# A change to a kernel

A Trainium2 kernel in Tile for eight cores. Each change is traced through the code before it is run; then its result is given, and at the end why.

## The inputs

From the reference program:

~~~python
kernel_name = 'mk_macaron_d1_jaxref_r4_be4fd2'
~~~

The reference program's inputs, by name, type and shape, before any split over the cores:

~~~text
L0_attn_x: bfloat16 [2, 4096, 256]
L0_attn_Wq: bfloat16 [256, 256]
L0_attn_Wk: bfloat16 [256, 256]
L0_attn_Wv: bfloat16 [256, 256]
L0_attn_Wb: bfloat16 [256, 4]
L0_attn_conv_q_w: bfloat16 [256, 1, 4]
L0_attn_conv_k_w: bfloat16 [256, 1, 4]
L0_attn_conv_v_w: bfloat16 [256, 1, 4]
L0_attn_rms_w: bfloat16 [64]
L0_attn_Wo: bfloat16 [256, 256]
L0_ffn_gate_w: bfloat16 [256, 8]
L0_ffn_w1: bfloat16 [8, 256, 128]
L0_ffn_w2: bfloat16 [8, 128, 256]
L0_ffn_w3: bfloat16 [8, 256, 128]
~~~

## The kernel

This version passes the check below. Lines that stand in the diff are not repeated here, as marked.

~~~python
import contextlib
import numpy as np
import ml_dtypes
import concourse.bass as bass
import concourse.tile as tile
from concourse import mybir
ACT = mybir.ActivationFunctionType
OP = mybir.AluOpType
AX = mybir.AxisListType
BF = mybir.dt.bfloat16
F32 = mybir.dt.float32
# ... lines 12 to 17 stand in the diff
    p = np.arange(128)[:, None]
    c = np.arange(128)[None, :]
    cols = {}
    parts = []
    off = 0
    def add(name, arr):
        nonlocal off
        cols[name] = (off, arr.shape[1])
        parts.append(arr.astype(np.float32))
        off += arr.shape[1]
    add("ident", (p == c))
    add("negident", -(p == c).astype(np.float32))
    add("upper", (p <= c))
    bd = ((p // 64) == (c // 64))
    add("bd", bd)
    add("negbd", -bd.astype(np.float32))
    c64 = np.arange(64)[None, :]
    for b in LEV:
        blk, e = c64 // b, c64 % b
        col = blk * 2 * b + e
        add("lev%d" % b, -((p // b % 2 == 1) & (p // (2 * b) == col // (2 * b))).astype(np.float32))
    add("ind", ((p // 64) == np.arange(2)[None, :]))
    add("i64", ((p % 64) == c64))
    add("eye16", np.tile(np.eye(16).reshape(1, 256), (128, 1)))
    return cols, np.concatenate(parts, axis=1).astype(ml_dtypes.bfloat16)
def even(ap, b):
    return ap.rearrange("p u (n two b) -> p u n two b", two=2, b=b)[:, :, :, 0, :]
def odd(ap, b):
    return ap.rearrange("p u (n two b) -> p u n two b", two=2, b=b)[:, :, :, 1, :]
def ev1(ap, b):
# ... lines 48 to 63 stand in the diff
def _kernel(tc, ins, out, st):
    nc = tc.nc
    cols, carr = _consts()
    cdram = nc.inline_tensor(carr, name="consts_tab")
    prm = np.zeros((8, 4), np.float32)
    for r in range(8):
        q = r % 4
        prm[r] = [float(q > 0), float(q > 0), float(q > 1), float(q > 2)]
    pdram = nc.inline_tensor(prm, name="core_tab")
    zdram = nc.inline_tensor(np.zeros((1, 4096), ml_dtypes.bfloat16), name="zero_tab")
    const = st.enter_context(tc.tile_pool(name="const", bufs=1))
    big = st.enter_context(tc.tile_pool(name="big", bufs=1))
    wk = st.enter_context(tc.tile_pool(name="wk", bufs=2))
    wk3 = st.enter_context(tc.tile_pool(name="wk3", bufs=3))
    ps = st.enter_context(tc.tile_pool(name="ps", bufs=3, space=bass.MemoryType.PSUM))
    psy = st.enter_context(tc.tile_pool(name="psy", bufs=2, space=bass.MemoryType.PSUM))
    dram = st.enter_context(tc.tile_pool(name="dram", bufs=1, space=bass.MemoryType.DRAM))
    attst = contextlib.ExitStack()
    att = attst.enter_context(tc.tile_pool(name="att", bufs=1))
    flip = [0]
    solo = [False]
    def psf(shape, dt=F32):
# ... lines 86 to 91 stand in the diff
    x_sb = big.tile([128, 8, 256], BF, name="x_sb")
    xv = ins["L0_attn_x"][0].rearrange("(i p) d -> p i d", p=128)
    C = const.tile([128, carr.shape[1]], BF, name="C")
    gate = const.tile([128, 2, 8], BF, name="gate")
    w1 = const.tile([128, 2, 8, 128], BF, name="w1")
    w3 = const.tile([128, 2, 8, 128], BF, name="w3")
    w2 = const.tile([128, 8, 256], BF, name="w2")
    wqkv = const.tile([128, 2, 3, 256], BF, name="wqkv")
    wb = const.tile([128, 2, 4], BF, name="wb")
    wo = const.tile([128, 2, 256], BF, name="wo")
# ... lines 102 to 116 stand in the diff
    for n, nm in enumerate(("q", "k", "v")):
        nc.sync.dma_start(out=cw[:, 2 * n:2 * n + 2, :], in_=ins["L0_attn_conv_%s_w" % nm].rearrange("(k p) o t -> p k (o t)", p=128))
    nc.sync.dma_start(out=wo[:], in_=ins["L0_attn_Wo"].rearrange("(k p) n -> p k n", p=128))
    rv = ins["L0_attn_rms_w"].rearrange("(p o) -> p o", o=1)
    nc.sync.dma_start(out=rw[0:64], in_=rv)
    nc.sync.dma_start(out=rw[64:128], in_=rv)
    pid = nc.gpsimd.partition_id()
    nc.gpsimd.dma_start(out=prmt[:], in_=pdram[bass.ds(pid, 1), :].to_broadcast([128, 4]))
    vpid = nc.vector.partition_id()
    def cst(name):
        o, n = cols[name]
        return C[:, o:o + n]
    ident = cst("ident")
    nhalf = const.tile([128, 16], F32, name="nhalf")
    nc.gpsimd.memset(nhalf[:], -0.5)
    diag = const.tile([128, 6, 4, 128], BF, name="diag")
    wos = const.tile([128, 2, 256], BF, name="wos")
    def gpow(ap, n, a=None):
        i1 = nhalf[:, 0:n]
        if a:
            i1 = i1.rearrange("p (a b) -> p a b", a=a)
        nc.gpsimd.tensor_tensor(out=ap, in0=ap, in1=i1, op=OP.pow)
    x1 = big.tile([128, 8, 256], F32, name="x1")
    qpt = big.tile([128, 8, 2, 128], BF, name="qpt")
    oloc = big.tile([128, 8, 256], BF, name="oloc")
    ssqe = big.tile([128, 8, 4], F32, name="ssqe")
# ... lines 143 to 152 stand in the diff
    Ua = att.tile([128, 8, 4, 128], BF, name="Ua")
    ktok = att.tile([128, 8, 256], BF, name="ktok")
    kvb = att.tile([128, 8, 2, 256], BF, name="kvb")
    WUa = att.tile([128, 8, 2, 256], BF, name="WUa")
    MTa = att.tile([128, 8, 2, 128], BF, name="MTa")
    QeTa = att.tile([128, 8, 2, 128], BF, name="QeTa")
# ... lines 159 to 165 stand in the diff
    nc.sync.dma_start(out=Ua[:].rearrange("p a b c -> p (a b c)"), in_=zrow)
    for t in ybuf.values():
        nc.sync.dma_start(out=t[:].rearrange("p a b -> p (a b)"), in_=zdram[0:1, 0:1024].to_broadcast([128, 1024]))
    def stats(src, t0, nt):
        mv = wk.tile([128, nt, 2], F32, name="mv")
        for i in range(nt):
            bst = wk3.tile([128, 6], F32, name="bst")
            nc.vector.bn_stats(out=bst[:], in_=src[:, t0 + i, :])
            nc.vector.bn_aggr(out=mv[:, i, :], in_=bst[:])
        rstd = wk.tile([128, nt], F32, name="rstd")
        nc.vector.tensor_scalar(out=rstd[:], in0=mv[:, :, 1], scalar1=EPS, scalar2=None, op0=OP.add)
        gpow(rstd[:], nt)
        return mv, rstd
    def norm_T(src, i, mv, rstd, j, dst, sl, pfn, lo=None):
        xn = wk3.tile([128, 256], BF, name="xn")
        nc.vector.tensor_scalar(out=xn[:], in0=src[:, i, :], scalar1=mv[:, j, 0:1], scalar2=rstd[:, j:j + 1], op0=OP.subtract, op1=OP.mult)
        pt = pfn([128, 2, 128], BF)
        for k in range(2):
            nc.tensor.transpose(pt[:, k, :], xn[:, k * 128:(k + 1) * 128], ident)
        nc.scalar.copy(out=dst[:, :, sl], in_=pt[:])
        if lo is not None:
            xf = wk3.tile([128, 256], F32, name="xf")
            nc.vector.tensor_scalar(out=xf[:], in0=src[:, i, :], scalar1=mv[:, j, 0:1], scalar2=rstd[:, j:j + 1], op0=OP.subtract, op1=OP.mult)
            xl = wk3.tile([128, 256], BF, name="xl")
            nc.gpsimd.tensor_tensor(out=xl[:], in0=xf[:], in1=xn[:], op=OP.subtract)
            pl = pfn([128, 2, 128], BF)
            for k in range(2):
                nc.tensor.transpose(pl[:, k, :], xl[:, k * 128:(k + 1) * 128], ident)
            nc.scalar.copy(out=lo[:, :, sl], in_=pl[:])
    def gating(src, t0, nt, exact):
        n = nt * 128
# ... lines 197 to 206 stand in the diff
            for a, xx in enumerate(parts):
                for k in range(2):
                    nc.tensor.matmul(lg[:, i, :], xx[:, k, i * 128:(i + 1) * 128], gate[:, k, :], start=(k == 0 and a == 0),
                                     stop=(k == 1 and a == len(parts) - 1))
        mx = wk.tile([128, nt, 8], F32, name="mx")
        for i in range(nt):
            nc.vector.max(out=mx[:, i, :], in_=lg[:, i, :])
        sh = [128, nt, 8]
        d = wk.tile(sh, F32, name="d")
        nc.vector.tensor_tensor(out=d[:], in0=lg[:], in1=mx[:, :, 0:1].to_broadcast(sh), op=OP.subtract)
        th = wk.tile(sh, F32, name="th")
# ... lines 218 to 224 stand in the diff
        ex = wk.tile(sh, F32, name="ex")
        nc.vector.scalar_tensor_tensor(out=ex[:], in0=th[:], scalar=1.0, in1=den[:], op0=OP.add, op1=OP.mult)
        z = wk.tile([128, nt], F32, name="z")
        nc.vector.tensor_reduce(out=z[:], in_=ex[:], axis=AX.X, op=OP.add)
        nc.vector.reciprocal(out=z[:], in_=z[:])
# ... lines 230 to 237 stand in the diff
        xsl, hl = {}, {}
        def s1(e):
            sb = psf([128, n])
            for i in range(nt):
                nc.tensor.matmul(sb[:, i * 128:(i + 1) * 128], s[:, i, e:e + 1].to_broadcast([128, 128]), ident, start=True, stop=True)
            sbs = wk.tile([128, 1, n], BF, name="sbs")
            nc.scalar.copy(out=sbs[:, 0, :], in_=sb[:])
            xs = wk.tile([128, 2, n], BF, name="xs")
            nc.vector.tensor_tensor(out=xs[:], in0=xT[:], in1=sbs[:].to_broadcast([128, 2, n]), op=OP.mult)
            xsl[e] = xs
        def s2(e):
            xs = xsl.pop(e)
            h1 = psf([128, n])
            h3 = psf([128, n])
            for w, hh in ((w1, h1), (w3, h3)):
                for k in range(2):
                    nc.tensor.matmul(hh[:], w[:, k, e, :], xs[:, k, :], start=(k == 0), stop=(k == 1))
            a = wk.tile([128, n], BF, name="a")
            nc.scalar.activation(out=a[:], in_=h1[:], func=ACT.Silu)
            h = wk3.tile([128, n], BF, name="h")
            nc.vector.tensor_tensor(out=h[:], in0=h3[:], in1=a[:], op=OP.mult)
            hl[e] = h
        def s3(e):
            h = hl.pop(e)
            for i in range(nt):
                nc.tensor.matmul(yb[i // 2][:, i % 2, :], h[:, i * 128:(i + 1) * 128], w2[:, e, :],
                                 start=(e == 0 and i % 2 == 0), stop=(e == 7), skip_group_check=True)
        s1(0)
        for e in range(9):
            if e + 1 < 8:
                s1(e + 1)
            if e < 8:
                s2(e)
            if e >= 1:
# ... lines 272 to 289 stand in the diff
        if j % 3 == 2:
# ... lines 291 to 420 stand in the diff
        Up = Ua[:, 2 * pi:2 * pi + 2].rearrange("p t h c -> p (t h) c")
        for b in LEV:
            nb = 64 // b
            y = ybuf[b, pi % 2]
            py = psa([128, 8, 64])
            for n, (t, h) in enumerate(tl):
# ... lines 427 to 433 stand in the diff
                for n, (t, h) in enumerate(tl):
                    nc.tensor.matmul(pT[:, n, :], Ua[:, t, h, :], ev1(y[:, n, :], b), start=False, stop=True, skip_group_check=True)
                nc.scalar.copy(out=even(Tp, b), in_=pT[:].rearrange("p u (n b) -> p u n b", b=b))
            pU = psa([128, 8, 64])
            if b == 32:
                nc.tensor.matmul(pU[:].rearrange("p u (n b) -> p u n b", b=b), ident, odd(Up, b), start=True, stop=False, skip_group_check=True)
            for n, (t, h) in enumerate(tl):
                nc.tensor.matmul(pU[:, n, :], y[:, n, :], od1(Ua[:, t, h, :], b), start=(b != 32), stop=True, skip_group_check=True)
            pv = pU[:].rearrange("p u (n b) -> p u n b", b=b)
            if b == 16:
                nc.vector.tensor_tensor(out=odd(Up, b), in0=pv, in1=odd(Up, b), op=OP.add)
            elif b == 32:
# ... lines 446 to 452 stand in the diff
        nc.gpsimd.memset(X[0][:], 0.0)
        for pr in range(2):
            nc.gpsimd.tensor_copy(out=X[0][:, pr, 0:128], in_=ident)
    def wu(pi):
        for t in (2 * pi, 2 * pi + 1):
            pw = psa([128, 4, 128])
# ... lines 459 to 465 stand in the diff
            t, pr = 2 * pi + n // 2, n % 2
# ... lines 467 to 473 stand in the diff
            start_chain()
        Xo = X[0]
        Xs[t] = Xo
        px = psa([128, 2, 256])
        Xn = att.tile([128, 2, 256], BF, name="Xc%d" % t)
        for pr in range(2):
            nc.tensor.matmul(px[:, pr, :], MTa[:, t, pr, :], Xo[:, pr, :], start=True, stop=False, skip_group_check=True)
            nc.tensor.matmul(px[:, pr, 128:256], ktok[:, t, pr * 128:(pr + 1) * 128], WUa[:, t, 1, pr * 128:(pr + 1) * 128], start=False, stop=True, skip_group_check=True)
        nc.scalar.copy(out=Xn[:, :, 0:128], in_=px[:, :, 0:128])
        nc.vector.tensor_tensor(out=Xn[:, :, 128:256], in0=px[:, :, 128:256], in1=cst("bd").unsqueeze(1).to_broadcast([128, 2, 128]), op=OP.mult)
        X[0] = Xn
    def qe(pi):
        pq = psa([128, 2, 2, 128])
        for t in (0, 1):
            for hh in range(4):
                h = hh % 2
# ... lines 490 to 496 stand in the diff
        for n in range(2):
            t = 2 * pi + n
            for pr in range(2):
                nc.tensor.matmul(pp[:, n, pr, :], Xs[t][:, pr, 0:128], QeTa[:, t, pr, :], start=True, stop=True)
        for n in range(2):
            t = 2 * pi + n
            for pr in range(2):
                nc.tensor.matmul(po[:, n, pr * 128:(pr + 1) * 128], QeTa[:, t, pr, :], Xs[t][:, pr, 128:256], start=True, stop=False, skip_group_check=True)
                for h in range(2):
                    hh = 2 * pr + h
# ... lines 507 to 532 stand in the diff
        if e == 0:
            nc.vector.tensor_copy(out=cwf[:], in_=cw[:])
            nc.vector.tensor_copy(out=rwf[:], in_=rw[:])
        if 1 <= e <= 8:
            for n in range(3 * (e - 1), 3 * e):
# ... lines 538 to 553 stand in the diff
    for pr in range(2):
# ... lines 555 to 572 stand in the diff
        nc.gpsimd.memset(sbd[:], 0.0)
        cc.wait_inc(recv, inc, acquire=[sall[:]])
    ssel = big.tile([128, 3, 2, 2, 64], BF, name="ssel")
    nc.vector.tensor_copy(out=ssel[:].rearrange("p j a b c -> p j (a b c)"), in_=sall[:, bass.ds((vpid // 4) * 4, 3), :])
    for j in range(3):
        for h in range(2):
            hs = slice(64 * h, 64 * h + 64)
            if j:
                nc.vector.scalar_tensor_tensor(out=ptb[hs, j, :, 64 * h:64 * h + 64], in0=ssel[hs, j, :, 0, :], scalar=prmt[hs, 1 + j:2 + j],
                                               in1=iw[hs, j, :].unsqueeze(1).to_broadcast([64, 2, 64]), op0=OP.mult, op1=OP.add)
            nc.vector.tensor_scalar(out=sbd[hs, j, :, 64 * h:64 * h + 64], in0=ssel[hs, j, :, 1, :], scalar1=prmt[hs, 1 + j:2 + j], scalar2=None, op0=OP.mult)
    S0 = sbd[:, 0]
    for j in (1, 2):
        pz = psa([128, 2, 128])
        for pr in range(2):
            nc.tensor.matmul(pz[:, pr, :], ptb[:, j, pr, :], S0[:, pr, :], start=True, stop=True)
        Sn = wk.tile([128, 2, 128], BF, name="Sn")
        nc.vector.tensor_tensor(out=Sn[:], in0=pz[:], in1=sbd[:, j], op=OP.add)
        S0 = Sn
# ... lines 592 to 600 stand in the diff
            for a in range(m):
# ... lines 602 to 608 stand in the diff
            osq = op_.tile([128, 2, 256], F32, name="osq", bufs=2)
            nc.scalar.activation(out=osq[:, 0:m], in_=o[:, i:i + m], func=ACT.Square)
# ... lines 611 to 617 stand in the diff
            nc.vector.tensor_tensor(out=on[:].rearrange("p (h d) -> p h d", h=4), in0=o[:, i, :].rearrange("p (h d) -> p h d", h=4),
                                    in1=ms[:, i, :].unsqueeze(2).to_broadcast([128, 4, 64]), op=OP.mult)
            pt2 = psa([128, 2, 128], BF)
            for k in range(2):
                nc.tensor.transpose(pt2[:, k, :], on[:, k * 128:(k + 1) * 128], ident)
            oT = op_.tile([128, 2, 128], BF, name="oT", bufs=3)
            nc.scalar.copy(out=oT[:], in_=pt2[:])
            pwo = psa([128, 256])
# ... lines 626 to 644 stand in the diff
~~~

## The check

Each version is built for the chip and then run in the instruction-level simulator with its race detector on. The run must end, and the outputs must be finite and agree with the reference within bounds. A version can fail by a data race, a semaphore race, a deadlock, NaN or inf, wrong values, a read of memory that it has not written, or a refusal by the build. The simulator fills memory that was never written with NaN and refuses most reads of bytes that still belong to an earlier tile. Tile gives a tile its slot at its first write; tiles of one tag take their slots in the order in which the code first writes them, while other ready work may be reordered; a deadlock over slots is found when the kernel is built.

## Change 1, to the kernel above

~~~diff
--- before.py
+++ after.py
@@ -12,6 +12,7 @@
 GROUPS = [list(range(8))]
 EPS = 1e-5
 LEV = (16, 32, 64)
+BL = ((0, 3), (3, 3), (6, 2))
 def input_shard_spec():
     return {"L0_attn_x": ("core_a", ("core_b", "hbm"), None)}
 def _consts():
@@ -48,16 +49,6 @@
     return ap.rearrange("p (n two b) -> p n two b", two=2, b=b)[:, :, 0, :]
 def od1(ap, b):
     return ap.rearrange("p (n two b) -> p n two b", two=2, b=b)[:, :, 1, :]
-def run(*streams):
-    live = [list(x) if isinstance(x, tuple) else [x, 1] for x in streams]
-    while live:
-        for it in list(live):
-            for _ in range(it[1]):
-                try:
-                    next(it[0])
-                except StopIteration:
-                    live.remove(it)
-                    break
 def kernel(tc, ins, outs):
     with contextlib.ExitStack() as st:
         _kernel(tc, ins, outs[0], st)
@@ -86,6 +77,8 @@
         return ps.tile(shape, dt, tag="f", name="mmf")
     def psa(shape, dt=F32):
         flip[0] += 1
+        if solo[0] and flip[0] % 8 < 2:
+            return psy.tile(shape, dt, tag="y", name="y")
         if solo[0] and flip[0] % 2:
             return ps.tile(shape, dt, tag="f", name="mmf")
         return ps.tile(shape, dt, tag="a", name="mma")
@@ -102,15 +95,15 @@
     cw = const.tile([128, 6, 4], BF, name="cw")
     rw = const.tile([128, 1], BF, name="rw")
     prmt = const.tile([128, 4], F32, name="prmt")
-    nc.sync.dma_start(out=x_sb[:, 7:8, :], in_=xv[:, 7:8, :])
+    nc.sync.dma_start(out=x_sb[:, 1:4, :], in_=xv[:, 0:3, :])
+    nc.scalar.dma_start(out=x_sb[:, 0:1, :], in_=xv[:, 7:8, :])
     nc.scalar.dma_start(out=C[:], in_=cdram[:, :])
     nc.sync.dma_start(out=gate[:], in_=ins["L0_ffn_gate_w"].rearrange("(k p) e -> p k e", p=128))
-    nc.sync.dma_start(out=x_sb[:, 0:4, :], in_=xv[:, 0:4, :])
+    nc.sync.dma_start(out=x_sb[:, 4:8, :], in_=xv[:, 3:7, :])
     for k in range(2):
         nc.scalar.dma_start(out=w1[:, k], in_=ins["L0_ffn_w1"][:, k * 128:(k + 1) * 128, :].rearrange("e p h -> p e h"))
         nc.sync.dma_start(out=w3[:, k], in_=ins["L0_ffn_w3"][:, k * 128:(k + 1) * 128, :].rearrange("e p h -> p e h"))
     nc.sync.dma_start(out=w2[:], in_=ins["L0_ffn_w2"].rearrange("e h d -> h e d"))
-    nc.sync.dma_start(out=x_sb[:, 4:7, :], in_=xv[:, 4:7, :])
     for n, nm in enumerate(("Wq", "Wk", "Wv")):
         nc.sync.dma_start(out=wqkv[:, :, n, :], in_=ins["L0_attn_" + nm].rearrange("(k p) n -> p k n", p=128))
     nc.sync.dma_start(out=wb[:], in_=ins["L0_attn_Wb"].rearrange("(k p) n -> p k n", p=128))
@@ -143,10 +136,9 @@
     xnT = att.tile([128, 2, 1024], BF, name="xnT")
     u = att.tile([128, 6, 1027], BF, name="u")
     kT = att.tile([128, 2, 1024], BF, name="kT")
-    vT = att.tile([128, 2, 512], BF, name="vT")
     qT = att.tile([128, 2, 1024], BF, name="qT")
-    qbd = att.tile([128, 2, 2, 512], BF, name="qbd")
-    kbd = att.tile([128, 4, 2, 2, 128], BF, name="kbd")
+    qbd = att.tile([128, 2, 2, 384], BF, name="qbd")
+    kbd = att.tile([128, 3, 2, 2, 128], BF, name="kbd")
     ATa = att.tile([128, 8, 4, 128], BF, name="ATa")
     AQa = att.tile([128, 8, 4, 128], BF, name="AQa")
     Ta = att.tile([128, 8, 4, 128], BF, name="Ta")
@@ -159,7 +151,7 @@
     cbv = att.tile([128, 8, 2, 4], F32, name="cbv")
     ybuf = {(b, n): att.tile([128, 8, 128], BF, name="ybuf%d_%d" % (b, n)) for b in LEV for n in range(2)}
     zrow = zdram[0:1, :].to_broadcast([128, 4096])
-    zhalf = zdram[0:1, 0:2048].to_broadcast([128, 2048])
+    zhalf = zdram[0:1, 0:1536].to_broadcast([128, 1536])
     nc.sync.dma_start(out=qbd[:].rearrange("p a b c -> p (a b c)"), in_=zhalf)
     nc.sync.dma_start(out=kbd[:].rearrange("p i a b c -> p (i a b c)"), in_=zhalf)
     nc.sync.dma_start(out=Ta[:].rearrange("p a b c -> p (a b c)"), in_=zrow)
@@ -197,10 +189,8 @@
         xT = wk.tile([128, 2, n], BF, name="xT")
         xL = att.tile([128, 2, n], BF, name="xL") if exact else None
         mv, rstd = stats(src, t0, nt)
-        yield
         for i in range(nt):
             norm_T(src, t0 + i, mv, rstd, i, xT, slice(i * 128, i * 128 + 128), psf, xL)
-            yield
         lg = psf([128, nt, 8])
         parts = (xT, xL) if exact else (xT,)
         for i in range(nt):
@@ -218,7 +208,6 @@
         nc.scalar.activation(out=th[:], in_=d[:], func=ACT.Tanh, scale=0.5)
         sel = wk.tile(sh, F32, name="sel")
         nc.vector.tensor_tensor(out=sel[:], in0=lg[:], in1=mx[:, :, 1:2].to_broadcast(sh), op=OP.is_ge)
-        yield
         den = wk.tile(sh, F32, name="den")
         nc.vector.tensor_scalar(out=den[:], in0=th[:], scalar1=-1.0, scalar2=1.0, op0=OP.mult, op1=OP.add)
         nc.vector.reciprocal(out=den[:], in_=den[:])
@@ -230,8 +219,8 @@
         nc.vector.tensor_tensor(out=ex[:], in0=ex[:], in1=sel[:], op=OP.mult)
         s = wk.tile(sh, BF, name="s")
         nc.vector.tensor_tensor(out=s[:], in0=ex[:], in1=z[:].unsqueeze(2).to_broadcast(sh), op=OP.mult)
-        yield (xT, s)
-    def experts(src, t0, nt, dst, xT, s, extra=None):
+        return xT, s
+    def experts(src, t0, nt, dst, xT, s, rot=0, extra=None):
         n = nt * 128
         ny = (nt + 1) // 2
         yb = [psy.tile([128, 2, 256], F32, tag="y", name="y") for _ in range(ny)]
@@ -272,18 +261,13 @@
                 s3(e - 1)
             if extra:
                 extra(e)
-            yield
         for j in range(ny):
             m = min(2, nt - 2 * j)
-            nc.vector.scalar_tensor_tensor(out=dst[:, t0 + 2 * j:t0 + 2 * j + m, :], in0=yb[j][:, 0:m, :], scalar=0.5,
-                                           in1=src[:, t0 + 2 * j:t0 + 2 * j + m, :], op0=OP.mult, op1=OP.add)
-        yield
-    def ffn(src, t0, nt, dst, exact, extra=None):
-        r = None
-        for r in gating(src, t0, nt, exact):
-            yield
-        yield from experts(src, t0, nt, dst, r[0], r[1], extra)
-    def proj_j(g, j, lo, hi):
+            d0 = (t0 + 2 * j - rot) % 8
+            for a, n in ((0, m),) if d0 + m <= 8 else ((0, 1), (1, 1)):
+                nc.vector.scalar_tensor_tensor(out=dst[:, (d0 + a) % 8:(d0 + a) % 8 + n, :], in0=yb[j][:, a:a + n, :], scalar=0.5,
+                                               in1=src[:, t0 + 2 * j + a:t0 + 2 * j + a + n, :], op0=OP.mult, op1=OP.add)
+    def proj(j, lo, hi):
         p = psa([128, hi - lo])
         for k in range(2):
             nc.tensor.matmul(p[:], wqkv[:, k, j // 2, (j % 2) * 128:(j % 2) * 128 + 128], xnT[:, k, lo:hi], start=(k == 0), stop=(k == 1))
@@ -291,130 +275,129 @@
             nc.vector.tensor_copy(out=u[:, j, 3 + lo:3 + hi], in_=p[:])
         else:
             nc.scalar.copy(out=u[:, j, 3 + lo:3 + hi], in_=p[:])
+    def conv(j, lo, hi, dst):
+        p = psa([128, hi - lo])
+        for t in range(4):
+            nc.tensor.matmul(p[:], diag[:, j, t, :], u[:, j, lo + t:hi + t], start=(t == 0), stop=(t == 3))
+        nc.scalar.activation(out=dst, in_=p[:], func=ACT.Silu)
     def lnT(t0, nt):
         mv, rstd = stats(x1, t0, nt)
-        yield
         for i in range(nt):
             norm_T(x1, t0 + i, mv, rstd, i, xnT, slice((t0 + i) * 128, (t0 + i + 1) * 128), psa)
-            yield
     hmine = big.tile([128, 6, 3], BF, name="hmine")
     hall = big.tile([128, 8, 18], BF, name="hall")
     def halo():
-        yield from lnT(7, 1)
+        lnT(7, 1)
         p = psa([128, 6, 3])
         for j in range(6):
             for k in range(2):
                 nc.tensor.matmul(p[:, j, :], wqkv[:, k, j // 2, (j % 2) * 128:(j % 2) * 128 + 128], xnT[:, k, 1021:1024], start=(k == 0), stop=(k == 1))
         nc.vector.tensor_copy(out=hmine[:], in_=p[:])
-        yield
         with tc.collective(replica_groups=GROUPS, shared_outs=[hall[:]], sems=1) as cc:
             (recv,) = cc.sems
             inc = cc.remote_dma_broadcast_einops(hall[:], hmine[:].rearrange("p a b -> p (a b)"), remote_sem=recv, repeat="R p f -> S p R f")
             cc.wait_inc(recv, inc, acquire=[hall[:]])
-        yield
     def halo_in():
         nc.vector.tensor_scalar(out=u[:, :, 0:3].unsqueeze(1), in0=hall[:, bass.ds((vpid + 7) % 8, 1), :].rearrange("p o (a b) -> p o a b", a=6),
                                 scalar1=prmt[:, 0:1], scalar2=None, op0=OP.mult)
-    def prep(g):
-        base = 512 * g
-        cs = slice(base, base + 512)
-        yield from lnT(4 * g, 4 - g)
-        for j in range(6):
-            proj_j(g, j, base, base + 512)
-            yield
-        if g == 0:
+    def kv(b):
+        t0, nt = BL[b]
+        lo, hi = t0 * 128, (t0 + nt) * 128
+        n = hi - lo
+        for j in (2, 3, 4, 5):
+            proj(j, lo, hi)
+        if b == 0:
             halo_in()
-        dstt = (qT, qT, kT, kT, vT, vT)
-        sq = att.tile([128, 4, 512], BF, name="sq")
-        for j in (2, 3, 0, 1, 4, 5):
-            p = psa([128, 512])
-            for t in range(4):
-                nc.tensor.matmul(p[:], diag[:, j, t, :], u[:, j, base + t:base + t + 512], start=(t == 0), stop=(t == 3))
-            nc.scalar.activation(out=dstt[j][:, j % 2, cs if j < 4 else slice(0, 512)], in_=p[:], func=ACT.Silu)
-            if j == 3:
-                nc.gpsimd.tensor_tensor(out=sq[:, 2:4, :], in0=kT[:, :, cs], in1=kT[:, :, cs], op=OP.mult)
-            if j == 1:
-                for h in range(2):
-                    nc.gpsimd.tensor_copy(out=qbd[64 * h:64 * h + 64, :, h, :], in_=qT[64 * h:64 * h + 64, :, cs])
-                nc.gpsimd.tensor_tensor(out=sq[:, 0:2, :], in0=qT[:, :, cs], in1=qT[:, :, cs], op=OP.mult)
-            yield
-        ts = slice(4 * g, 4 * g + 4)
-        pss = psa([128, 4, 8])
-        for i in range(4):
+        vT = att.tile([128, 2, n], BF, name="vT", bufs=2)
+        sq = att.tile([128, 2, n], BF, name="sqk")
+        for j in (2, 3):
+            conv(j, lo, hi, kT[:, j - 2, lo:hi])
+        nc.gpsimd.tensor_tensor(out=sq[:], in0=kT[:, :, lo:hi], in1=kT[:, :, lo:hi], op=OP.mult)
+        for j in (4, 5):
+            conv(j, lo, hi, vT[:, j - 4, :])
+        ts = slice(t0, t0 + nt)
+        pss = psa([128, nt, 8])
+        for i in range(nt):
+            for k in range(2):
+                nc.tensor.matmul(pss[:, i, 4:8], xnT[:, k, lo + i * 128:lo + (i + 1) * 128], wb[:, k, :], start=(k == 0), stop=(k == 1))
             for c in range(2):
-                nc.tensor.matmul(pss[:, i, 2 * c:2 * c + 2], sq[:, 2 + c, i * 128:(i + 1) * 128], cst("ind"), start=True, stop=True)
-            for k in range(2):
-                nc.tensor.matmul(pss[:, i, 4:8], xnT[:, k, base + i * 128:base + (i + 1) * 128], wb[:, k, :], start=(k == 0), stop=(k == 1))
-        bt = wk.tile([128, 4, 4], F32, name="bt")
+                nc.tensor.matmul(pss[:, i, 2 * c:2 * c + 2], sq[:, c, i * 128:(i + 1) * 128], cst("ind"), start=True, stop=True)
+        bt = wk.tile([128, nt, 4], F32, name="bt")
         nc.scalar.activation(out=bt[:], in_=pss[:, :, 4:8], func=ACT.Tanh, scale=0.5)
-        rk = wk.tile([128, 4, 4], F32, name="rk")
+        rk = wk.tile([128, nt, 4], F32, name="rk")
         nc.vector.tensor_copy(out=rk[:], in_=pss[:, :, 0:4])
-        gpow(rk[:], 16, 4)
+        gpow(rk[:], 4 * nt, nt)
         nc.vector.tensor_scalar(out=bt[:], in0=bt[:], scalar1=0.5, scalar2=0.5, op0=OP.mult, op1=OP.add)
         nc.vector.tensor_tensor(out=cbv[:, ts, 1, :], in0=bt[:], in1=rk[:], op=OP.mult)
         nc.vector.tensor_tensor(out=cbv[:, ts, 0, :], in0=cbv[:, ts, 1, :], in1=rk[:], op=OP.mult)
-        yield
-        for i in range(4 * g, 4 * g + 4):
+        for i in range(t0, t0 + nt):
             tk = slice(i * 128, (i + 1) * 128)
             pt = psa([128, 2, 256], BF)
             for k in range(2):
                 nc.tensor.transpose(pt[:, 0, k * 128:(k + 1) * 128], kT[:, k, tk], ident)
-                nc.tensor.transpose(pt[:, 1, k * 128:(k + 1) * 128], vT[:, k, (i % 4) * 128:(i % 4 + 1) * 128], ident)
+                nc.tensor.transpose(pt[:, 1, k * 128:(k + 1) * 128], vT[:, k, (i - t0) * 128:(i - t0 + 1) * 128], ident)
             nc.scalar.copy(out=ktok[:, i, :], in_=pt[:, 0, :])
             nc.vector.tensor_tensor(out=kvb[:, i].rearrange("p n (h d) -> p (n h) d", h=4), in0=pt[:].rearrange("p n (h d) -> p (n h) d", h=4),
                                     in1=cbv[:, i].rearrange("p n h -> p (n h)").unsqueeze(2).to_broadcast([128, 8, 64]), op=OP.mult)
-            yield
             pk = psa([128, 2, 128], BF)
             for k in range(2):
                 nc.tensor.transpose(pk[:, k, :], kvb[:, i, 0, k * 128:(k + 1) * 128], ident)
-            nc.scalar.copy(out=kbd[0:64, i % 4, :, 0, :], in_=pk[0:64])
-            nc.vector.tensor_copy(out=kbd[64:128, i % 4, :, 1, :], in_=pk[64:128])
-            yield
+            nc.scalar.copy(out=kbd[0:64, i - t0, :, 0, :], in_=pk[0:64])
+            nc.vector.tensor_copy(out=kbd[64:128, i - t0, :, 1, :], in_=pk[64:128])
             pa = psa([128, 4, 128])
             for pr in range(2):
-                nc.tensor.matmul(pa[:, 2 * pr:2 * pr + 2, :], kT[:, pr, tk], kbd[:, i % 4, pr], start=True, stop=True)
+                nc.tensor.matmul(pa[:, 2 * pr:2 * pr + 2, :], kT[:, pr, tk], kbd[:, i - t0, pr], start=True, stop=True)
             nc.scalar.copy(out=ATa[:, i], in_=pa[:])
-            yield
-        d1 = dram.tile([128, 256], BF, name="d1_%d" % g)
+    def inv(b, eng):
+        t0, nt = BL[b]
+        np_ = nt * 32
+        d1 = dram.tile([np_, 256], BF, name="d1_%d" % b)
         d1v = d1[:].rearrange("(u k) (e c) -> k e u c", k=8, e=16)
         for k in range(8):
             ks = slice(16 * k, 16 * k + 16)
-            nc.sync.dma_start(out=d1v[k], in_=ATa[ks, 4 * g:4 * g + 4, :, ks].rearrange("e t h c -> e (t h) c"))
-        BT = att.tile([128, 16, 16], BF, name="BT")
+            nc.sync.dma_start(out=d1v[k], in_=ATa[ks, t0:t0 + nt, :, ks].rearrange("e t h c -> e (t h) c"))
+        BT = att.tile([np_, 16, 16], BF, name="BT%d" % (b % 2))
         nc.sync.dma_start(out=BT[:].rearrange("p e c -> p (e c)"), in_=d1[:])
-        yield
-        for i in range(4 * g, 4 * g + 4):
-            tk = slice(i * 128, (i + 1) * 128)
-            pb = psa([128, 4, 128])
-            for pr in range(2):
-                nc.tensor.matmul(pb[:, 2 * pr:2 * pr + 2, :], kT[:, pr, tk], qbd[:, pr, :, (i % 4) * 128:(i % 4 + 1) * 128], start=True, stop=True)
-            nc.vector.tensor_tensor(out=AQa[:, i], in0=pb[:], in1=cst("upper").unsqueeze(1).to_broadcast([128, 4, 128]), op=OP.mult)
-            yield
-        psq = psa([128, 4, 4])
-        for i in range(4):
-            for c in range(2):
-                nc.tensor.matmul(psq[:, i, 2 * c:2 * c + 2], sq[:, c, i * 128:(i + 1) * 128], cst("ind"), start=True, stop=True)
-        nc.vector.tensor_scalar(out=ssqe[:, ts, :], in0=psq[:], scalar1=64.0 * EPS, scalar2=None, op0=OP.mult)
-        yield
-        Tm = att.tile([128, 16, 16], F32, name="Tm")
-        nc.gpsimd.tensor_copy(out=Tm[:].rearrange("p a b -> p (a b)"), in_=cst("eye16"))
-        tmp = att.tile([128, 16, 16], F32, name="tmpm")
+        Tm = att.tile([np_, 16, 16], F32, name="Tm%d" % (b % 2))
+        nc.gpsimd.tensor_copy(out=Tm[:].rearrange("p a b -> p (a b)"), in_=cst("eye16")[0:np_])
+        tmp = att.tile([np_, 16, 16], F32, name="tmpm%d" % (b % 2))
         for j in range(15):
-            sh = [128, 15 - j, j + 1]
-            nc.gpsimd.tensor_tensor(out=tmp[:, j + 1:16, 0:j + 1], in0=BT[:, j, j + 1:16].unsqueeze(2).to_broadcast(sh),
-                                    in1=Tm[:, j, 0:j + 1].unsqueeze(1).to_broadcast(sh), op=OP.mult)
-            nc.gpsimd.tensor_tensor(out=Tm[:, j + 1:16, 0:j + 1], in0=Tm[:, j + 1:16, 0:j + 1], in1=tmp[:, j + 1:16, 0:j + 1], op=OP.subtract)
-        TU = att.tile([128, 2, 16, 16], BF, name="TU")
-        nc.gpsimd.tensor_copy(out=TU[:, 0], in_=Tm[:])
-        nc.gpsimd.tensor_copy(out=TU[:, 1], in_=Tm[:].rearrange("p a b -> p b a"))
-        d2 = dram.tile([128, 2, 256], BF, name="d2_%d" % g)
+            sh = [np_, 15 - j, j + 1]
+            eng.tensor_tensor(out=tmp[:, j + 1:16, 0:j + 1], in0=BT[:, j, j + 1:16].unsqueeze(2).to_broadcast(sh),
+                              in1=Tm[:, j, 0:j + 1].unsqueeze(1).to_broadcast(sh), op=OP.mult)
+            eng.tensor_tensor(out=Tm[:, j + 1:16, 0:j + 1], in0=Tm[:, j + 1:16, 0:j + 1], in1=tmp[:, j + 1:16, 0:j + 1], op=OP.subtract)
+        TU = att.tile([np_, 2, 16, 16], BF, name="TU%d" % (b % 2))
+        eng.tensor_copy(out=TU[:, 0], in_=Tm[:])
+        eng.tensor_copy(out=TU[:, 1], in_=Tm[:].rearrange("p a b -> p b a"))
+        d2 = dram.tile([np_, 2, 256], BF, name="d2_%d" % b)
         nc.sync.dma_start(out=d2[:], in_=TU[:].rearrange("p w a b -> p w (a b)"))
         d2v = d2[:].rearrange("(u k) w (r c) -> w k r u c", k=8, r=16)
         for k in range(8):
             ks = slice(16 * k, 16 * k + 16)
             for w, dst in ((0, Ta), (1, Ua)):
-                nc.sync.dma_start(out=dst[ks, 4 * g:4 * g + 4, :, ks].rearrange("e t h c -> e (t h) c"), in_=d2v[w, k])
-        yield
+                nc.sync.dma_start(out=dst[ks, t0:t0 + nt, :, ks].rearrange("e t h c -> e (t h) c"), in_=d2v[w, k])
+    def qpath(b):
+        t0, nt = BL[b]
+        lo, hi = t0 * 128, (t0 + nt) * 128
+        n = hi - lo
+        for j in (0, 1):
+            proj(j, lo, hi)
+        sq = att.tile([128, 2, n], BF, name="sqq")
+        for j in (0, 1):
+            conv(j, lo, hi, qT[:, j, lo:hi])
+        for h in range(2):
+            nc.gpsimd.tensor_copy(out=qbd[64 * h:64 * h + 64, :, h, 0:n], in_=qT[64 * h:64 * h + 64, :, lo:hi])
+        nc.gpsimd.tensor_tensor(out=sq[:], in0=qT[:, :, lo:hi], in1=qT[:, :, lo:hi], op=OP.mult)
+        for i in range(t0, t0 + nt):
+            pb = psa([128, 4, 128])
+            for pr in range(2):
+                nc.tensor.matmul(pb[:, 2 * pr:2 * pr + 2, :], kT[:, pr, i * 128:(i + 1) * 128], qbd[:, pr, :, (i - t0) * 128:(i - t0 + 1) * 128], start=True, stop=True)
+            nc.vector.tensor_tensor(out=AQa[:, i], in0=pb[:], in1=cst("upper").unsqueeze(1).to_broadcast([128, 4, 128]), op=OP.mult)
+        psq = psa([128, nt, 4])
+        for i in range(nt):
+            for c in range(2):
+                nc.tensor.matmul(psq[:, i, 2 * c:2 * c + 2], sq[:, c, i * 128:(i + 1) * 128], cst("ind"), start=True, stop=True)
+        nc.vector.tensor_scalar(out=ssqe[:, t0:t0 + nt, :], in0=psq[:], scalar1=64.0 * EPS, scalar2=None, op0=OP.mult)
     def levels(pi):
         tl = [(t, h) for t in (2 * pi, 2 * pi + 1) for h in range(4)]
         Tp = Ta[:, 2 * pi:2 * pi + 2].rearrange("p t h c -> p (t h) c")
@@ -427,7 +410,6 @@
                 nc.tensor.matmul(py[:, n, :], ATa[:, t, h, :], ev1(Ta[:, t, h, :], b), start=True, stop=True)
             nc.vector.tensor_tensor(out=even(y[:], b), in0=py[:].rearrange("p u (n b) -> p u n b", b=b),
                                     in1=cst("lev%d" % b).rearrange("p (n b) -> p n b", b=b).unsqueeze(1).to_broadcast([128, 8, nb, b]), op=OP.mult)
-            yield
             if b < 64:
                 pT = psa([128, 8, 64])
                 nc.tensor.matmul(pT[:].rearrange("p u (n b) -> p u n b", b=b), ident, even(Tp, b), start=True, stop=False, skip_group_check=True)
@@ -446,7 +428,6 @@
                 nc.scalar.copy(out=odd(Up, b), in_=pv)
             else:
                 nc.scalar.copy(out=Up[0:64, :, 64:128], in_=pU[0:64])
-            yield
     X = [None]
     def start_chain():
         X[0] = wk.tile([128, 2, 256], BF, name="X")
@@ -459,7 +440,6 @@
             for h in range(4):
                 nc.tensor.matmul(pw[:, h, :], Ua[:, t, h, :], kvb[:, t, :, h * 64:(h + 1) * 64], start=True, stop=True)
             nc.scalar.copy(out=WUa[:, t].rearrange("p w (h d) -> p h w d", h=4), in_=pw[:].rearrange("p h (w d) -> p h w d", w=2))
-            yield
         pm = psa([128, 4, 128])
         nc.tensor.matmul(pm[:], ident, cst("negident").unsqueeze(1).to_broadcast([128, 4, 128]), start=True, stop=False, skip_group_check=True)
         for n in range(4):
@@ -467,7 +447,6 @@
             nc.tensor.matmul(pm[:, n, :], WUa[:, t, 0, pr * 128:(pr + 1) * 128], ktok[:, t, pr * 128:(pr + 1) * 128], start=False, stop=True, skip_group_check=True)
         nc.vector.tensor_tensor(out=MTa[:, 2 * pi:2 * pi + 2].rearrange("p t a b -> p (t a) b"), in0=pm[:],
                                 in1=cst("negbd").unsqueeze(1).to_broadcast([128, 4, 128]), op=OP.mult)
-        yield
     Xs = {}
     def chain(t):
         if X[0] is None:
@@ -490,7 +469,6 @@
                 nc.tensor.matmul(pq[64 * h:64 * h + 64, t, hh // 2, :], WUa[:, 2 * pi + t, 0, hh * 64:(hh + 1) * 64], AQa[:, 2 * pi + t, hh, :], start=True, stop=True)
         nc.vector.tensor_tensor(out=QeTa[:, 2 * pi:2 * pi + 2], in0=qT[:, :, 256 * pi:256 * pi + 256].rearrange("p a (t c) -> p t a c", t=2),
                                 in1=pq[:], op=OP.subtract)
-        yield
     def outs_(pi):
         pp = psa([128, 2, 2, 128])
         po = psa([128, 2, 256])
@@ -507,26 +485,6 @@
                     nc.tensor.matmul(po[:, n, hh * 64:(hh + 1) * 64], AQa[:, t, hh, :], WUa[:, t, 1, hh * 64:(hh + 1) * 64], start=False, stop=True, skip_group_check=True)
         nc.scalar.copy(out=qpt[:, 2 * pi:2 * pi + 2], in_=pp[:])
         nc.vector.tensor_copy(out=oloc[:, 2 * pi:2 * pi + 2, :], in_=po[:])
-        yield
-    def lv(g):
-        a, b = levels(2 * g), levels(2 * g + 1)
-        for _ in range(6):
-            next(a, None)
-            next(b, None)
-            yield
-        next(a, None)
-        next(b, None)
-    def post(g):
-        for pi in (2 * g, 2 * g + 1):
-            yield from wu(pi)
-            for t in (2 * pi, 2 * pi + 1):
-                chain(t)
-                yield
-    def late(g):
-        for pi in (2 * g, 2 * g + 1):
-            yield from qe(pi)
-        for pi in (2 * g, 2 * g + 1):
-            yield from outs_(pi)
     cwf = const.tile([128, 6, 4], F32, name="cwf")
     rwf = const.tile([128, 1], F32, name="rwf")
     def weights_prep(e):
@@ -538,16 +496,41 @@
                 nc.vector.tensor_scalar(out=diag[:, n // 4, n % 4, :], in0=ident, scalar1=cwf[:, n // 4, n % 4:n % 4 + 1], scalar2=None, op0=OP.mult)
         if e == 8:
             nc.vector.tensor_scalar(out=wos[:], in0=wo[:], scalar1=rwf[:], scalar2=None, op0=OP.mult)
-    run(ffn(x_sb, 7, 1, x1, True))
-    run(ffn(x_sb, 0, 4, x1, True, weights_prep), halo())
-    run(ffn(x_sb, 4, 3, x1, True), (prep(0), 3))
+    ga = gating(x_sb, 0, 4, True)
+    gb = gating(x_sb, 4, 4, True)
+    experts(x_sb, 0, 4, x1, *ga, rot=1, extra=weights_prep)
+    halo()
+    experts(x_sb, 4, 4, x1, *gb, rot=1)
+    lnT(0, 3)
+    kv(0)
+    inv(0, nc.gpsimd)
     solo[0] = True
-    run(prep(1), lv(0))
-    def first():
-        yield from post(0)
-        yield from late(0)
-    run(lv(1), first())
-    run(post(1))
+    lnT(3, 4)
+    kv(1)
+    inv(1, nc.gpsimd)
+    kv(2)
+    inv(2, nc.vector)
+    levels(0)
+    wu(0)
+    chain(0)
+    chain(1)
+    levels(1)
+    levels(2)
+    levels(3)
+    wu(1)
+    chain(2)
+    chain(3)
+    wu(2)
+    chain(4)
+    chain(5)
+    wu(3)
+    chain(6)
+    chain(7)
+    for b in range(3):
+        qpath(b)
+    for pi in range(4):
+        qe(pi)
+        outs_(pi)
     smine = big.tile([128, 2, 2, 64], BF, name="smine")
     Xl = X[0]
     ptp = psa([128, 2, 128], BF)
@@ -555,18 +538,18 @@
         nc.tensor.transpose(ptp[:, pr, :], Xl[:, pr, 0:128], ident)
     for h in range(2):
         hs = slice(64 * h, 64 * h + 64)
-        nc.vector.tensor_copy(out=smine[hs, :, 0, :], in_=ptp[hs, :, 64 * h:64 * h + 64])
+        mark = nc.vector.tensor_copy(out=smine[hs, :, 0, :], in_=ptp[hs, :, 64 * h:64 * h + 64])
         nc.scalar.copy(out=smine[hs, :, 1, :], in_=Xl[hs, :, 128 + 64 * h:128 + 64 * h + 64])
     sall = big.tile([128, 8, 256], BF, name="sall")
     with tc.collective(replica_groups=GROUPS, shared_outs=[sall[:]], sems=1) as cc:
         (recv,) = cc.sems
         inc = cc.remote_dma_broadcast_einops(sall[:], smine[:].rearrange("p a b c -> p (a b c)"), remote_sem=recv, repeat="R p f -> S p R f")
-        run(late(1))
         iw = big.tile([128, 3, 64], F32, name="iw")
-        for j in range(3):
-            om = wk.tile([128, 1], F32, name="om")
-            nc.vector.tensor_scalar(out=om[:], in0=prmt[:, 1 + j:2 + j], scalar1=-1.0, scalar2=1.0, op0=OP.mult, op1=OP.add)
-            nc.vector.tensor_scalar(out=iw[:, j, :], in0=cst("i64"), scalar1=om[:], scalar2=None, op0=OP.mult)
+        with tc.issue_after(mark.ins):
+            for j in range(3):
+                om = wk.tile([128, 1], F32, name="om")
+                nc.vector.tensor_scalar(out=om[:], in0=prmt[:, 1 + j:2 + j], scalar1=-1.0, scalar2=1.0, op0=OP.mult, op1=OP.add)
+                nc.vector.tensor_scalar(out=iw[:, j, :], in0=cst("i64"), scalar1=om[:], scalar2=None, op0=OP.mult)
         ptb = big.tile([128, 3, 2, 128], BF, name="ptb")
         sbd = big.tile([128, 3, 2, 128], BF, name="sbd")
         nc.gpsimd.memset(ptb[:], 0.0)
@@ -592,9 +575,9 @@
     attst.close()
     op_ = st.enter_context(tc.tile_pool(name="outp", bufs=1, reuse_waits="tile"))
     ostage = op_.tile([128, 8, 256], BF, name="ostage")
-    ob = [op_.tile([128, 4, 256], F32, name="o%d" % g) for g in range(2)]
+    ob = op_.tile([128, 8, 256], F32, name="o")
     def fin(t0, nt):
-        o = ob[t0 // 4]
+        o = ob[:, t0:t0 + nt]
         for i in range(0, nt, 2):
             m = min(2, nt - i)
             pc = psa([128, m, 256])
@@ -602,7 +585,6 @@
                 for pr in range(2):
                     nc.tensor.matmul(pc[:, a, pr * 128:(pr + 1) * 128], qpt[:, t0 + i + a, pr, :], S0[:, pr, :], start=True, stop=True)
             nc.vector.tensor_tensor(out=o[:, i:i + m, :], in0=pc[:], in1=oloc[:, t0 + i:t0 + i + m, :], op=OP.add)
-            yield
         ms = wk.tile([128, nt, 4], F32, name="ms")
         for i in range(0, nt, 2):
             m = min(2, nt - i)
@@ -611,7 +593,6 @@
             nc.vector.tensor_reduce(out=ms[:, i:i + m, :].rearrange("p t h -> p (t h)"), in_=osq[:, 0:m].rearrange("p t (h d) -> p (t h) d", h=4), axis=AX.X, op=OP.add)
         nc.vector.scalar_tensor_tensor(out=ms[:], in0=ms[:], scalar=1.0 / 64, in1=ssqe[:, t0:t0 + nt, :], op0=OP.mult, op1=OP.add)
         gpow(ms[:], 4 * nt, nt)
-        yield
         for i in range(nt):
             t = t0 + i
             on = op_.tile([128, 256], BF, name="on", bufs=3)
@@ -626,19 +607,21 @@
             for k in range(2):
                 nc.tensor.matmul(pwo[:], oT[:, k, :], wos[:, k, :], start=(k == 0), stop=(k == 1))
             nc.vector.tensor_tensor(out=x1[:, t, :], in0=pwo[:], in1=x1[:, t, :], op=OP.add)
-            yield
     ov = out[:, :, :].flatten().rearrange("(r i p d) -> p r i d", r=8, i=8, p=128)
-    def send(g):
-        oall = op_.tile([128, 8, 4, 256], BF, name="oall%d" % g)
+    def send(t0, nt):
+        oall = op_.tile([128, 8, nt, 256], BF, name="oall%d" % t0)
         with tc.collective(replica_groups=GROUPS, shared_outs=[oall[:]], sems=1) as cc:
             (recv,) = cc.sems
-            inc = cc.remote_dma_broadcast_einops(oall[:].rearrange("p r i d -> p r (i d)"), ostage[:, 4 * g:4 * g + 4].rearrange("p i d -> p (i d)"),
+            inc = cc.remote_dma_broadcast_einops(oall[:].rearrange("p r i d -> p r (i d)"), ostage[:, t0:t0 + nt].rearrange("p i d -> p (i d)"),
                                                  remote_sem=recv, repeat="R p f -> S p R f")
             cc.wait_inc(recv, inc, acquire=[oall[:]])
         for r in range(8):
-            nc.sync.dma_start(out=ov[:, r, 4 * g:4 * g + 4], in_=oall[:, r])
-    run(fin(0, 4))
-    run(ffn(x1, 0, 4, ostage, False), fin(4, 4))
-    send(0)
-    run(ffn(x1, 4, 4, ostage, False))
-    send(1)
+            nc.sync.dma_start(out=ov[:, r, t0:t0 + nt], in_=oall[:, r])
+    G2 = ((0, 4), (4, 2), (6, 2))
+    gs = []
+    for t0, nt in G2:
+        fin(t0, nt)
+        gs.append(gating(x1, t0, nt, False))
+    for (t0, nt), g in zip(G2, gs):
+        experts(x1, t0, nt, ostage, *g)
+        send(t0, nt)
~~~

### Trace

1. Hunks in order.
   - `BL` is added; `run` is removed.
   - `psa` gains `if solo[0] and flip[0] % 8 < 2`, which sends two of eight calls to `psy` tag "y".
   - `x_sb` is loaded rotated: slot 0 holds tile 7, slots 1..7 hold tiles 0..6.
   - `vT` becomes a local tile with `bufs=2`; `qbd` and `kbd` shrink to 384 columns and 3 entries; `zhalf` is 1536 wide.
   - `gating` stops being a generator and returns `xT, s`. `experts` gains `rot` and splits its final write.
   - `proj`, `conv`, `kv`, `inv` and `qpath` replace `prep`; their scratch tags are "sqk", "sqq", "BT0/1", "Tm0/1", "tmpm0/1" and "TU0/1".
   - `levels`, `wu`, `qe`, `outs_`, `lnT` and `halo` lose their yields, and the main sequence is straight-line.
   - `iw` work is put under `tc.issue_after(mark.ins)`.
   - `ob` becomes one tile. `send(t0, nt)` runs for `G2 = ((0, 4), (4, 2), (6, 2))`, with all three gatings before any experts.

2. Rotation: does every `x1` slot get its own tile? With `rot=1`, t0=0, j=0: d0 = -1 % 8 = 7, m=2, and 7+2 > 8, so the pieces are (0,1) to slot 7 from `x_sb` 0 (tile 7) and (1,1) to slot 0 from `x_sb` 1 (tile 0). For j=1, d0=1, slots 1-2 take `x_sb` 2-3 (tiles 1, 2). For t0=4, d0=3 and d0=5 fill 3-4 and 5-6. All eight slots are written once. The loop rebinds `n`, which `s1` and `s2` close over, but both have finished their calls by then. `lnT(7,1)` in `halo`, `lnT(0,3)` and `lnT(3,4)` cover all eight xnT tiles.

3. Zero fills and shapes. `qbd` is 2·2·384 = 1536 elements and `kbd` 3·2·2·128 = 1536, matching `zhalf`. In `kv(2)`, nt=2 uses entries 0 and 1 of `kbd`; off-diagonal halves stay zero since only `kbd[0:64, ..., 0, :]` and `kbd[64:128, ..., 1, :]` are rewritten. In `inv`, `np_` is 96, 96, 64, and the dram tile has nt·4 units of 8 rows, that is nt·32. The views agree.

4. Are reads in the middle section preceded by writes? `levels(1)` reads `Ta` and `Ua` of tiles 2 and 3, from `inv(0)` and `inv(1)`, both earlier. `halo_in` comes in `kv(0)` before its convs. It fills all six rows of `u[:, :, 0:3]`, so `qpath(0)` has its halo as well. `qpath` writes `AQa` before `qe` and `outs_` read it. `outs_` reads `Xs[t]`, and each `Xc%d` has its own tag; the initial "X" tile is the only one of its tag. `vT`, "sqk" and "sqq" are produced and consumed within one call.

5. First pair of gatings: `ga` and `gb` are both complete before `experts(x_sb, 0, 4, ...)`. The pool is `wk = ... bufs=2`, and the returned tiles are `xT = wk.tile([128, 2, n], BF, name="xT")` and `s = wk.tile(sh, BF, name="s")`. Two of each are live in two slots, so they fit. `xL` has one slot in `att`, but its last reader is the `lg` matmul inside the same gating, so the second `xL` can follow. PSUM tag "f" tiles of both gatings are drained before experts need them. This order closes.

6. The same question at the end, with three entries of `G2`. The loop
   `for t0, nt in G2: fin(t0, nt); gs.append(gating(x1, t0, nt, False))`
   runs to completion before `for (t0, nt), g in zip(G2, gs): experts(...)`. Trip 0 takes `xT` slot 0, trip 1 takes slot 1. Trip 2 (t0=6, nt=2) needs a third slot of tag "xT". The pair from step 5 is already released at that point, since its experts come much earlier. When can slot 0 be freed? Its last reader is `experts(x1, 0, 4, ...)`, in `nc.vector.tensor_tensor(out=xs[:], in0=xT[:], ...)` of `s1(7)`, written after trip 2's gating.

7. Could the scheduler run that reader first, since it depends on no data from trip 2? Ready work may be reordered, so the test is whether experts(0) reaches its `xT` reads without anything from gating 2. `s1(0)` begins `sb = psf([128, n])`, tag "f" in `ps` with three slots. Trip 2 of `gating` comes earlier in the code with these tag "f" tiles: `pt` for i=0, `pt` for i=1 (from `norm_T(..., psf, xL)`), and `lg = psf([128, nt, 8])`.
   - `pt` 0 and `pt` 1 are first written by transposes of `xn`, which need no `xT` slot. Their reader `nc.scalar.copy(out=dst[:, :, sl], in_=pt[:])` writes the third `xT`, so it blocks.
   - `lg` is first written by `nc.tensor.matmul(lg[:, i, :], xx[:, k, ...], gate[:, k, :], ...)` with `parts = (xT,)`, as `exact` is False. It reads the third `xT`, so it blocks as well.
   - Tiles of one tag are first written in code order, so `sb` of experts(0) cannot be first written before `lg`.

8. The circle: third `xT` waits for release of the first `xT`; that waits for `s1(0)..s1(7)` of experts(0); `s1(0)` needs `sb`, which must follow `lg` in tag "f"; `lg` needs the third `xT`. No schedule that keeps the tag order breaks it, and it does not depend on timing. The tag is shared whatever `n` is, as the name is "xT" each time and slots are sized to the largest. Tile "s" would form the same circle on its own: its third writer also waits for experts(0), whose `s1` reads `s`, though by then `lg` has been written, so that circle would also need another blocked tag.

9. The last sentence of step 8 weakens only the "s" circle; the "xT" circle stands by itself. Does an unseen line give `xT` more slots? Its allocation is printed as diff context without `bufs`, and `wk` is printed with `bufs=2`. In the earlier version `run(ffn(x1, 0, 4, ...), fin(4, 4))` and the next `ffn` kept each gating beside its own experts, so no third `xT` ever had to exist with the first unread.

10. Remaining places. `psa` on tag "y": `ps` takes 3+3 banks and `psy` 2, eight in all, which is the Trainium skill's bank count. Those "y" tiles are read within their blocks and come before `yb` of the last experts. `inv(2, nc.vector)` uses SBUF operands starting at partition 0. `oall` totals 16+8+8 KiB per partition, equal to the previous two of 16 KiB; `ob` keeps 8 KiB. `send` three times uses separate tags. None of these shows a fault that is met before the slot allocation.

11. Weighing: one fault is certain on every schedule, three gated blocks held in two `xT` slots with PSUM tag "f" order closing the circle. It is met while slots are allocated, before simulation. Forecast: the build will report a deadlock over slots.

Verdict before the run: it deadlocks (chance of passing: 4 in 100).

### Result

The version deadlocked.

~~~text
concourse.bass_interp.DeadlockException: Deadlock detected!
Tile xT_2473 (needed by I-2489, InstTensorCopy from kernel.py::177) is waiting for a slot of tag 'xT' (without tag= or offset=, a tile's tag is its name) of pool 'wk' (bufs=2); all of that tag's slots are held by xT_2285, xT_2391.
If the tiles on a line above must be live at the same time, raise bufs= for their tag or give some of them another tag.
Core 0, ins I-2497, InstMatmult from kernel.py::199 deadlocked waiting for instruction I-2489, InstTensorCopy from kernel.py::177 to complete in instruction I-2497
Core 0, ins I-2498, InstMatmult from kernel.py::199 deadlocked waiting for instruction I-2489, InstTensorCopy from kernel.py::177 to complete in instruction I-2498
Core 0, ins I-2498, InstMatmult from kernel.py::199 deadlocked waiting for instruction I-2497, InstMatmult from kernel.py::199 to start in instruction I-2498
Core 0, ins I-2499, InstMatmult from kernel.py::199 deadlocked waiting for instruction I-2498, InstMatmult from kernel.py::199 to start in instruction I-2499
Core 0, ins I-2502, InstMax from kernel.py::203 deadlocked waiting for instruction I-2500, InstMatmult from kernel.py::199 to complete in instruction I-2502
Core 0, ins I-2502, InstMax from kernel.py::203 deadlocked waiting for instruction I-2498, InstMatmult fr
~~~

## Trying a fix

Steps 6 to 8 found it: I-2489, line 177's copy, needs xT_2473, the third "xT", while xT_2285 and xT_2391 hold both slots; line 199's I-2497 and I-2498 wait behind it. Three "xT" and "s" slots are needed; "outp" supplies them from space that "att" released.

~~~diff
--- before.py
+++ after.py
@@ -187,5 +187,5 @@
     def gating(src, t0, nt, exact):
         n = nt * 128
-        xT = wk.tile([128, 2, n], BF, name="xT")
+        xT = wk.tile([128, 2, n], BF, name="xT") if exact else op_.tile([128, 2, n], BF, name="xT", bufs=3)
         xL = att.tile([128, 2, n], BF, name="xL") if exact else None
         mv, rstd = stats(src, t0, nt)
@@ -218,5 +218,5 @@
         nc.vector.reciprocal(out=z[:], in_=z[:])
         nc.vector.tensor_tensor(out=ex[:], in0=ex[:], in1=sel[:], op=OP.mult)
-        s = wk.tile(sh, BF, name="s")
+        s = wk.tile(sh, BF, name="s") if exact else op_.tile(sh, BF, name="s", bufs=3)
         nc.vector.tensor_tensor(out=s[:], in0=ex[:], in1=z[:].unsqueeze(2).to_broadcast(sh), op=OP.mult)
         return xT, s
~~~

Three gatings now have three slots each for "xT" and "s", so the last copy waits for no expert block. `op_` is bound before the first call with `exact` False. The slots add about 6.2 KiB to "outp", which holds near 52 KiB where "att" held about 125 KiB; a third slot in "wk" could have overfilled the nearly full first phase. The remaining risk is a hidden race or value fault in the rewritten middle section. Chance of passing: 82 in 100.

The patched version passed the check.

The patched version passed, so no slot deadlock remains; it was not run on a chip. The patch cures the fault, keeps all three gatings ahead of the experts and gives up only space in "outp". The cause says 'Three "xT" and "s" slots are needed': three live "xT" are needed, but for "s" no circle is shown, and that edit was not tested alone. That a third slot in "wk" would overfill stayed an untested estimate.

## Why change 1 failed

The stated rule decides it: tiles of one tag are first written in code order. So `sb` of `experts(x1, 0, 4, ...)` cannot pass the third gating's `lg` in tag "f", although its data are ready. Before the change, `ffn` kept each gating beside its own experts, so no third `xT` was first written while two were still to be read.

On a chip. The build stops while the instructions are being ordered, so no program exists and nothing reaches a chip.

The trace in hindsight. Steps 6 to 8 decided it, and the message confirms their first half. Four matmuls, nt=2 times k=2, would be I-2497 to I-2500, and `InstMax` waits on I-2500, which agrees with the (6, 2) block. The return path through `sb` is read from the code.

Step 8 is false where it says the tile "s" "would form the same circle on its own". By then `lg` is written and can be read out, so `sb` can take an "f" slot, and no circle through "s" alone shows; the same sentence and step 9 withdraw it. The patched version gives both tags a third slot, so its pass does not test "s" apart.

To carry over. When a change runs a producer over several blocks before any consumer, count the tiles it returns against `bufs` of their tag, and check whether the freeing consumer must first write a tile of a tag in which the blocked producer has an earlier tile whose first write waits for the missing slot, or has tiles that hold every slot and cannot be released without it.
